# A change to a kernel

A Trainium2 kernel in Tile for eight cores. Each change is traced through the code before it is run; then its result is given, and at the end why.

## The inputs

From the reference program:

~~~python
kernel_name = 'mk_xattn_seq_d2_seqx_r4_8c29da'
~~~

The reference program's inputs, by name, type and shape, before any split over the cores:

~~~text
x: bfloat16 [2, 512, 320]
ctx_768: bfloat16 [2, 1024, 192]
L0_xattn_w_q: bfloat16 [320, 320]
L0_xattn_w_k: bfloat16 [192, 320]
L0_xattn_w_v: bfloat16 [192, 320]
L0_xattn_w_k_dis: bfloat16 [192, 320]
L0_xattn_w_v_dis: bfloat16 [192, 320]
L0_xattn_w_out: bfloat16 [320, 320]
L0_xattn_b_out: bfloat16 [320]
L1_xattn_Wq: bfloat16 [320, 320]
L1_xattn_Wk: bfloat16 [192, 320]
L1_xattn_Wv: bfloat16 [192, 320]
L1_xattn_Wo: bfloat16 [320, 320]
L1_xattn_bo: bfloat16 [320]
~~~

## The kernel

This version passes the check below.

~~~python
import concourse.bass as bass
from concourse import mybir
from concourse.kernels.custom_comms.operand import get_peer_info
from concourse.libnrt import PhysicalAddress, logical_to_physical_core_id
BF = mybir.dt.bfloat16
F32 = mybir.dt.float32
ALU = mybir.AluOpType
ACT = mybir.ActivationFunctionType
PS = bass.MemoryType.PSUM
EC = [(0, 112), (112, 112), (224, 96)]
N_KB = 8
SHIFT = 32.0
def input_shard_spec():
    return {
        "x": ("core_a", ("core_b", "hbm"), None),
        "ctx_768": ("core_a", None, None),
    }
def kernel(tc, ins, outs):
    nc = tc.nc
    out = outs[0]
    x, ctx = ins["x"], ins["ctx_768"]
    with (
        tc.tile_pool(name="const", bufs=1) as cp,
        tc.tile_pool(name="work", bufs=1) as wp,
        tc.tile_pool(name="pt", bufs=4) as ptp,
        tc.tile_pool(name="psS", bufs=2, space=PS) as psS,
        tc.tile_pool(name="psM", bufs=2, space=PS) as psM,
    ):
        x_sb = cp.tile([128, 336], BF, name="x_sb")
        nc.vector.memset(x_sb[:, 320:336], 0.0)
        nc.sync.dma_start(out=x_sb[:, 0:320], in_=x[0, :, :])
        ctx_sb = cp.tile([128, N_KB, 192], BF, name="ctx_sb")
        ctx_v = ctx[0, :, :].rearrange("(b p) c -> p b c", p=128)
        nc.scalar.dma_start(out=ctx_sb[:], in_=ctx_v)
        def load_rows(name, w, eng, cols=320):
            t = cp.tile([112, 3, cols], BF, name=name + "_sb")
            src = w[:, :]
            if cols != 320:
                nc.vector.memset(t[:, :, 320:cols], 0.0)
            eng.dma_start(out=t[:, 0:2, 0:320], in_=src[0:224, :].rearrange("(c p) e -> p c e", p=112))
            eng.dma_start(out=t[0:96, 2, 0:320], in_=src[224:320, :])
            return t
        def load_dc(name, w, eng, cols=320):
            t = cp.tile([96, 2, cols], BF, name=name + "_sb")
            if cols != 320:
                nc.vector.memset(t[:, :, 320:cols], 0.0)
            eng.dma_start(out=t[:, :, 0:320], in_=w[:, :].rearrange("(c p) e -> p c e", p=96))
            return t
        wq0 = load_rows("wq0", ins["L0_xattn_w_q"], nc.sync)
        wkd = load_dc("wkd", ins["L0_xattn_w_k_dis"], nc.scalar)
        wk0 = load_dc("wk0", ins["L0_xattn_w_k"], nc.sync)
        wvd = load_dc("wvd", ins["L0_xattn_w_v_dis"], nc.scalar)
        wv0 = load_dc("wv0", ins["L0_xattn_w_v"], nc.sync)
        wk1 = load_dc("wk1", ins["L1_xattn_Wk"], nc.scalar, cols=384)
        wout = cp.tile([80, 4, 320], BF, name="wout")
        nc.sync.dma_start(out=wout[:], in_=ins["L0_xattn_w_out"][:, :].rearrange("(c p) e -> p c e", p=80))
        wq1 = load_rows("wq1", ins["L1_xattn_Wq"], nc.gpsimd, cols=384)
        wv1 = load_dc("wv1", ins["L1_xattn_Wv"], nc.gpsimd)
        b0 = cp.tile([128, 320], BF, name="b0")
        nc.gpsimd.dma_start(out=b0[:], in_=ins["L0_xattn_b_out"][:].unsqueeze(0).broadcast_to([128, 320]))
        b1 = cp.tile([128, 320], BF, name="b1")
        nc.gpsimd.dma_start(out=b1[:], in_=ins["L1_xattn_bo"][:].unsqueeze(0).broadcast_to([128, 320]))
        wo = cp.tile([128, 3, 320], BF, name="wo")
        w1o = ins["L1_xattn_Wo"]
        nc.gpsimd.dma_start(out=wo[0:64, 0, :], in_=w1o[0:64, :])
        nc.gpsimd.dma_start(out=wo[:, 1:3, :], in_=w1o[64:320, :].rearrange("(c p) e -> p c e", p=128))
        def band(t, nblk, blk, val=1.0):
            extra = [[0, n] for n in t.shape[2:]]
            nc.gpsimd.memset(t[:], val)
            nc.gpsimd.affine_select(out=t[:], in_=t[:], compare_op=ALU.is_ge, fill=0.0, base=0,
                                    pattern=[[-blk, nblk]] + extra, channel_multiplier=1)
            nc.gpsimd.affine_select(out=t[:], in_=t[:], compare_op=ALU.is_ge, fill=0.0, base=blk - 1,
                                    pattern=[[blk, nblk]] + extra, channel_multiplier=-1)
        ident = cp.tile([128, 128], BF, name="ident")
        nc.gpsimd.memset(ident[:], 1.0)
        nc.gpsimd.affine_select(out=ident[:], in_=ident[:], compare_op=ALU.is_equal, fill=0.0, base=0,
                                pattern=[[-1, 128]], channel_multiplier=1)
        mk = cp.tile([80, 2, 48], BF, name="mk")
        band(mk, 2, 40)
        mv = cp.tile([80, 2, 48], BF, name="mv")
        nc.gpsimd.tensor_scalar(mv[:], mk[:], 0.5, None, op0=ALU.mult)
        nc.gpsimd.tensor_copy(mv[:, :, 16:32], mk[:, :, 16:32])
        b16 = cp.tile([96, 6, 16], BF, name="b16")
        band(b16, 6, 16)
        mq = cp.tile([128, 8], F32, name="mq")
        band(mq, 8, 16)
        v_sb = cp.tile([128, N_KB, 20, 17], BF, name="v_sb")
        nc.vector.memset(v_sb[:, :, :, 16:17], 1.0)
        xt = wp.tile([112, 3, 128], BF, name="xt")
        xps = psM.tile([112, 3, 128], BF, name="xps", tag="m")
        for j, (e0, n) in enumerate(EC):
            nc.tensor.transpose(xps[:, j, :], x_sb[:, e0:e0 + 112], ident[:])
        nc.vector.tensor_copy(xt[:], xps[:])
        ctxT = wp.tile([96, 2, 1024], BF, name="ctxT")
        tokT = wp.tile([96, 2, 48], BF, name="tokT")
        for h, kbs in enumerate(([0, 7, 1, 2], [3, 4, 5, 6])):
            cps = psS.tile([96, 4, 2, 128], BF, name="cps", tag="s")
            for i, kb in enumerate(kbs):
                for c in range(2):
                    nc.tensor.transpose(cps[:, i, c, :], ctx_sb[:, kb, c * 96:(c + 1) * 96], ident[:])
            for i, kb in enumerate(kbs):
                eng = nc.vector if i % 2 == 0 else nc.scalar
                (eng.tensor_copy if i % 2 == 0 else eng.copy)(ctxT[:, :, kb * 128:(kb + 1) * 128], cps[:, i, :, :])
            if h == 0:
                nc.gpsimd.tensor_copy(tokT[:, :, 0:16], ctxT[:, :, 0:16])
                nc.gpsimd.tensor_copy(tokT[:, :, 32:48], ctxT[:, :, 16:32])
                nc.gpsimd.tensor_copy(tokT[:, :, 16:32], ctxT[:, :, 1008:1024])
        qps = psM.tile([80, 4, 128], F32, name="qps", tag="m")
        for m in range(4):
            for j, (e0, n) in enumerate(EC):
                nc.tensor.matmul(qps[:, m, :], lhsT=wq0[0:n, j, m * 80:(m + 1) * 80], rhs=xt[0:n, j, :],
                                 start=j == 0, stop=j == 2)
        qt = wp.tile([80, 4, 128], BF, name="qt")
        nc.scalar.copy(qt[:], qps[:])
        def tok_proj(name, wdis, wan, mask):
            ps = psM.tile([80, 4, 48], F32, name=name + "_ps", tag="m")
            for m in range(4):
                cs = slice(m * 80, (m + 1) * 80)
                for w, ts in ((wdis, slice(0, 32)), (wan, slice(32, 48))):
                    for c in range(2):
                        nc.tensor.matmul(ps[:, m, ts], lhsT=w[:, c, cs], rhs=tokT[:, c, ts],
                                         start=c == 0, stop=c == 1)
            bd = wp.tile([80, 4, 2, 48], BF, name=name)
            nc.vector.tensor_tensor(bd[:], ps[:].unsqueeze(2).broadcast_to([80, 4, 2, 48]),
                                    mask[:].unsqueeze(1).broadcast_to([80, 4, 2, 48]), op=ALU.mult)
            return bd
        kbd = tok_proj("kbd", wkd, wk0, mk)
        s0 = psM.tile([96, 4, 128], F32, name="s0", tag="m")
        for m in range(4):
            nc.tensor.matmul(s0[:, m, :], lhsT=kbd[:, m, :, :], rhs=qt[:, m, :], start=True, stop=True)
        e0t = wp.tile([96, 4, 128], BF, name="e0t")
        nc.scalar.activation(e0t[:], s0[:], ACT.Exp, scale=float(40 ** -0.5))
        vbd = tok_proj("vbd", wvd, wv0, mv)
        l0 = psM.tile([96, 4, 128], F32, name="l0", tag="m")
        nc.tensor.matmul(l0[:], lhsT=b16[:], rhs=e0t[:], start=True, stop=True)
        r0 = wp.tile([96, 4, 128], BF, name="r0")
        with nc.allow_low_precision("bf16 softmax normaliser"):
            nc.vector.reciprocal(r0[:], l0[:])
        p0 = wp.tile([96, 4, 128], BF, name="p0")
        nc.vector.tensor_tensor(p0[:], e0t[:], r0[:], op=ALU.mult)
        vw = wp.tile([96, 4, 336], BF, name="vw")
        nc.gpsimd.memset(vw[:, :, 320:336], 0.0)
        for h in range(2):
            vps = psS.tile([96, 2, 512], F32, name="vps", tag="s")
            for i in range(2):
                m = 2 * h + i
                nc.tensor.matmul(vps[:, i, 0:320], lhsT=vbd[:, m, :, :], rhs=wout[:, m, :], start=True, stop=True)
            if h == 0:
                nc.scalar.copy(vw[:, 0:2, 0:320], vps[:, :, 0:320])
            else:
                nc.vector.tensor_copy(vw[:, 2:4, 0:320], vps[:, :, 0:320])
        xb = wp.tile([128, 336], BF, name="xb")
        nc.gpsimd.memset(xb[:, 320:336], 0.0)
        nc.gpsimd.tensor_tensor(xb[:, 0:320], x_sb[:, 0:320], b0[:], op=ALU.add)
        kt = wp.tile([128, 3, 1024], BF, name="kt")
        def k_chunk(m):
            ps = psS.tile([128, 2, 512], F32, name="kps", tag="s")
            for h in range(2):
                for c in range(2):
                    nc.tensor.matmul(ps[:, h, :], lhsT=wk1[:, c, m * 128:(m + 1) * 128],
                                     rhs=ctxT[:, c, h * 512:(h + 1) * 512], start=c == 0, stop=c == 1)
            nc.vector.tensor_copy(kt[:, m, 0:512], ps[:, 0, :])
            if m == 0:
                nc.scalar.copy(kt[:, m, 512:1024], ps[:, 1, :])
            else:
                nc.vector.tensor_copy(kt[:, m, 512:1024], ps[:, 1, :])
        k_chunk(0)
        x1ps = psM.tile([112, 3, 128], F32, name="x1ps", tag="m")
        for j, (e0, n) in enumerate(EC):
            nc.tensor.matmul(x1ps[:, j, :], lhsT=xb[:, e0:e0 + 112], rhs=ident[:], start=True, stop=False)
            for m in range(4):
                nc.tensor.matmul(x1ps[:, j, :], lhsT=vw[:, m, e0:e0 + 112], rhs=p0[:, m, :], start=False, stop=m == 3)
        x1t = wp.tile([112, 3, 128], BF, name="x1t")
        nc.vector.tensor_copy(x1t[:], x1ps[:])
        qbd = wp.tile([128, 5, 4, 128], BF, name="qbd")
        for m in range(3):
            q1 = psM.tile([128, 128], F32, name="q1", tag="m")
            for j, (e0, n) in enumerate(EC):
                nc.tensor.matmul(q1[:], lhsT=wq1[0:n, j, m * 128:(m + 1) * 128], rhs=x1t[0:n, j, :],
                                 start=j == 0, stop=j == 2)
            for hh in range(2 if m < 2 else 1):
                nc.vector.tensor_tensor(qbd[:, 2 * m + hh, :, :], q1[:].unsqueeze(1).broadcast_to([128, 4, 128]),
                                        mq[:, hh * 4:hh * 4 + 4].unsqueeze(2).broadcast_to([128, 4, 128]), op=ALU.mult)
        def v_blocks(kbs):
            ps = psM.tile([128, 512], F32, name="vp1", tag="m")
            (kb,) = kbs
            for c in range(2):
                nc.tensor.matmul(ps[:, 0:320], lhsT=ctxT[:, c, kb * 128:(kb + 1) * 128], rhs=wv1[:, c, :],
                                 start=c == 0, stop=c == 1)
            nc.vector.tensor_copy(v_sb[:, kb, :, 0:16], ps[:, 0:320].rearrange("p (h d) -> p h d", d=16))
        for kb in range(N_KB):
            v_blocks([kb])
        k_chunk(1)
        k_chunk(2)
        x1b = wp.tile([128, 320], F32, name="x1b")
        xbb = wp.tile([128, 320], F32, name="xbb")
        nc.gpsimd.tensor_tensor(xbb[:], xb[:, 0:320], b1[:], op=ALU.add)
        rps = psM.tile([128, 512], F32, name="rps", tag="m")
        for m in range(4):
            nc.tensor.matmul(rps[:, 0:320], lhsT=p0[:, m, :], rhs=vw[:, m, 0:320], start=m == 0, stop=m == 3)
        nc.vector.tensor_tensor(x1b[:], rps[:, 0:320], xbb[:], op=ALU.add)
        units = [(g, kb) for g in range(5) for kb in range(N_KB)]
        o_bf = wp.tile([128, 20, 16], BF, name="o_bf")
        rl = wp.tile([128, 20], F32, name="rl")
        ot = wp.tile([128, 3, 128], BF, name="ot")
        och = [(0, 64), (64, 128), (192, 128)]
        ops = {}
        def finish_group(g):
            o = ops.pop(g)
            nc.vector.reciprocal(rl[:, 4 * g:4 * g + 4], o[:, :, 16])
            nc.vector.tensor_tensor(o_bf[:, 4 * g:4 * g + 4, :], o[:, :, 0:16],
                                    rl[:, 4 * g:4 * g + 4].unsqueeze(2).broadcast_to([128, 4, 16]), op=ALU.mult)
            ch = {0: 0, 2: 1, 4: 2}.get(g)
            if ch is not None:
                c0, n = och[ch]
                t = psM.tile([128, 128], BF, name="otp", tag="m")
                nc.tensor.transpose(t[0:n, :], o_bf[:].rearrange("p h d -> p (h d)")[:, c0:c0 + n], ident[:])
                nc.vector.tensor_copy(ot[0:n, ch, :], t[0:n, :])
        def pv(tile_units, p):
            for i, (g, kb) in enumerate(tile_units):
                if kb == 0:
                    ops[g] = psM.tile([128, 4, 17], F32, name="o_ps", tag="m")
                for j in range(4):
                    nc.tensor.matmul(ops[g][:, j, :], lhsT=p[:, i, j, :], rhs=v_sb[:, kb, 4 * g + j, :],
                                     start=kb == 0 and j == 0, stop=kb == 7 and j == 3, skip_group_check=True)
                if kb == N_KB - 1:
                    finish_group(g)
        sizes = [1] + [3] * 13
        pend = []
        pos = 0
        for n in sizes:
            us = units[pos:pos + n]
            pos += n
            s = psS.tile([128, 3, 4, 128], F32, name="s", tag="s")
            for i, (g, kb) in enumerate(us):
                nc.tensor.matmul(s[:, i, :, :], lhsT=kt[:, g // 2, kb * 128:(kb + 1) * 128], rhs=qbd[:, g, :, :],
                                 start=True, stop=True)
            p = ptp.tile([128, 3, 4, 128], BF, name="p")
            nc.scalar.activation(p[:, 0:n, :, :], s[:, 0:n, :, :], ACT.Exp, scale=0.25, bias=-SHIFT)
            pend.append((us, p))
            if len(pend) > 1:
                pv(*pend.pop(0))
        while pend:
            pv(*pend.pop(0))
        fin = psM.tile([128, 512], F32, name="fin", tag="m")
        for ch, (c0, n) in enumerate(och):
            nc.tensor.matmul(fin[:, 0:320], lhsT=ot[0:n, ch, :], rhs=wo[0:n, ch, :], start=ch == 0, stop=ch == 2)
        mine = wp.tile([128, 320], BF, name="mine")
        nc.vector.tensor_tensor(mine[:], fin[:, 0:320], x1b[:], op=ALU.add)
        every = wp.tile([128, 8, 320], BF, name="every")
        nc.vector.memset(every[:], 0.0)
        out_v = out.rearrange("b (r p) e -> p (b r) e", p=128)
        with tc.collective(replica_groups=[list(range(8))], shared_outs=[every[:]], sems=1) as cc:
            for arm in tc.SwitchCoreId([mybir.EngineType.Pool], n=128):
                rank = arm.logical % 8
                root = arm.logical - rank
                def pa_of(r):
                    return PhysicalAddress.from_phys(
                        logical_to_physical_core_id(root + r, arm.node_id_4, trn_type="TRN2"), node_id=arm.node_id_4)
                if rank == 0:
                    cc.wait_entry_barrier(synchronizes=[every[:]])
                    inc = sum(bin(get_peer_info(pa_of(r), arm.pa).peer_dma_mask).count("1") for r in range(1, 8))
                    cc.wait_inc(cc.sems[0], inc, acquire=[every[:]])
                else:
                    peer = get_peer_info(arm.pa, pa_of(0))
                    cc.remote_dma(every[:, rank, :], mine[:], remote_sem=cc.sems[0], pid=peer.peer_pid,
                                  routing_id=peer.peer_routing_id, dma_engine_mask=peer.peer_dma_mask)
        nc.sync.dma_start(out=out_v[:, 0, :], in_=mine[:])
        nc.scalar.dma_start(out=out_v[:, 1:8, :], in_=every[:, 1:8, :])
~~~

## The check

Each version is built for the chip and then run in the instruction-level simulator with its race detector on. The run must end, and the outputs must be finite and agree with the reference within bounds. A version can fail by a data race, a semaphore race, a deadlock, NaN or inf, wrong values, a read of memory that it has not written, or a refusal by the build. The simulator fills memory that was never written with NaN and refuses most reads of bytes that still belong to an earlier tile. Tile gives a tile its slot at its first write; tiles of one tag take their slots in the order in which the code first writes them, while other ready work may be reordered; a deadlock over slots is found when the kernel is built.

## Change 1, to the kernel above

~~~diff
--- before.py
+++ after.py
@@ -6,6 +6,7 @@
 F32 = mybir.dt.float32
 ALU = mybir.AluOpType
 ACT = mybir.ActivationFunctionType
+ET = mybir.EngineType
 PS = bass.MemoryType.PSUM
 EC = [(0, 112), (112, 112), (224, 96)]
 N_KB = 8
@@ -19,239 +20,320 @@
     nc = tc.nc
     out = outs[0]
     x, ctx = ins["x"], ins["ctx_768"]
+    ctx0 = ctx[0, :, :]
     with (
         tc.tile_pool(name="const", bufs=1) as cp,
         tc.tile_pool(name="work", bufs=1) as wp,
-        tc.tile_pool(name="pt", bufs=4) as ptp,
-        tc.tile_pool(name="psS", bufs=2, space=PS) as psS,
-        tc.tile_pool(name="psM", bufs=2, space=PS) as psM,
+        tc.tile_pool(name="pt", bufs=14) as ptp,
+        tc.manual_schedule(),
     ):
-        x_sb = cp.tile([128, 336], BF, name="x_sb")
-        nc.vector.memset(x_sb[:, 320:336], 0.0)
-        nc.sync.dma_start(out=x_sb[:, 0:320], in_=x[0, :, :])
+        x_sb = cp.tile([128, 320], BF, name="x_sb")
+        tok = cp.tile([128, 192], BF, name="tok")
+        wq0 = cp.tile([112, 3, 320], BF, name="wq0")
+        wkd = cp.tile([96, 2, 320], BF, name="wkd")
+        wk0 = cp.tile([96, 2, 320], BF, name="wk0")
+        wvd = cp.tile([96, 2, 320], BF, name="wvd")
+        wv0 = cp.tile([96, 2, 320], BF, name="wv0")
+        wout = cp.tile([80, 4, 320], BF, name="wout")
         ctx_sb = cp.tile([128, N_KB, 192], BF, name="ctx_sb")
-        ctx_v = ctx[0, :, :].rearrange("(b p) c -> p b c", p=128)
-        nc.scalar.dma_start(out=ctx_sb[:], in_=ctx_v)
-        def load_rows(name, w, eng, cols=320):
-            t = cp.tile([112, 3, cols], BF, name=name + "_sb")
-            src = w[:, :]
-            if cols != 320:
-                nc.vector.memset(t[:, :, 320:cols], 0.0)
-            eng.dma_start(out=t[:, 0:2, 0:320], in_=src[0:224, :].rearrange("(c p) e -> p c e", p=112))
-            eng.dma_start(out=t[0:96, 2, 0:320], in_=src[224:320, :])
-            return t
-        def load_dc(name, w, eng, cols=320):
-            t = cp.tile([96, 2, cols], BF, name=name + "_sb")
-            if cols != 320:
-                nc.vector.memset(t[:, :, 320:cols], 0.0)
+        wk1 = cp.tile([96, 2, 384], BF, name="wk1")
+        wq1 = cp.tile([112, 3, 384], BF, name="wq1")
+        wv1 = cp.tile([96, 2, 320], BF, name="wv1")
+        wo = cp.tile([128, 3, 320], BF, name="wo")
+        b0 = cp.tile([128, 320], BF, name="b0")
+        b1 = cp.tile([128, 320], BF, name="b1")
+        v_sb = cp.tile([128, N_KB, 20, 17], BF, name="v_sb")
+        kbd = cp.tile([80, 4, 2, 48], BF, name="kbd")
+        vbd = cp.tile([80, 4, 2, 48], BF, name="vbd")
+        def rows(eng, t, w):
+            eng.dma_start(out=t[:, 0:2, 0:320], in_=w[0:224, :].rearrange("(c p) e -> p c e", p=112))
+            eng.dma_start(out=t[0:96, 2, 0:320], in_=w[224:320, :])
+        def dcs(eng, t, w):
             eng.dma_start(out=t[:, :, 0:320], in_=w[:, :].rearrange("(c p) e -> p c e", p=96))
-            return t
-        wq0 = load_rows("wq0", ins["L0_xattn_w_q"], nc.sync)
-        wkd = load_dc("wkd", ins["L0_xattn_w_k_dis"], nc.scalar)
-        wk0 = load_dc("wk0", ins["L0_xattn_w_k"], nc.sync)
-        wvd = load_dc("wvd", ins["L0_xattn_w_v_dis"], nc.scalar)
-        wv0 = load_dc("wv0", ins["L0_xattn_w_v"], nc.sync)
-        wk1 = load_dc("wk1", ins["L1_xattn_Wk"], nc.scalar, cols=384)
-        wout = cp.tile([80, 4, 320], BF, name="wout")
+        nc.vector.memset(tok[64:128, :], 0.0)
+        nc.vector.memset(tok[32:64, :], 0.0)
+        nc.sync.dma_start(out=x_sb[:], in_=x[0, :, :])
+        nc.scalar.dma_start(out=tok[0:32, :], in_=ctx0[0:32, :])
+        rows(nc.sync, wq0, ins["L0_xattn_w_q"])
+        nc.scalar.dma_start(out=tok[64:80, :], in_=ctx0[1008:1024, :])
+        dcs(nc.scalar, wkd, ins["L0_xattn_w_k_dis"])
+        dcs(nc.sync, wk0, ins["L0_xattn_w_k"])
+        nc.scalar.preload_act_table_set("natural_log_exp_and_others")
+        dcs(nc.sync, wvd, ins["L0_xattn_w_v_dis"])
+        dcs(nc.sync, wv0, ins["L0_xattn_w_v"])
         nc.sync.dma_start(out=wout[:], in_=ins["L0_xattn_w_out"][:, :].rearrange("(c p) e -> p c e", p=80))
-        wq1 = load_rows("wq1", ins["L1_xattn_Wq"], nc.gpsimd, cols=384)
-        wv1 = load_dc("wv1", ins["L1_xattn_Wv"], nc.gpsimd)
-        b0 = cp.tile([128, 320], BF, name="b0")
-        nc.gpsimd.dma_start(out=b0[:], in_=ins["L0_xattn_b_out"][:].unsqueeze(0).broadcast_to([128, 320]))
-        b1 = cp.tile([128, 320], BF, name="b1")
-        nc.gpsimd.dma_start(out=b1[:], in_=ins["L1_xattn_bo"][:].unsqueeze(0).broadcast_to([128, 320]))
-        wo = cp.tile([128, 3, 320], BF, name="wo")
-        w1o = ins["L1_xattn_Wo"]
-        nc.gpsimd.dma_start(out=wo[0:64, 0, :], in_=w1o[0:64, :])
-        nc.gpsimd.dma_start(out=wo[:, 1:3, :], in_=w1o[64:320, :].rearrange("(c p) e -> p c e", p=128))
-        def band(t, nblk, blk, val=1.0):
-            extra = [[0, n] for n in t.shape[2:]]
-            nc.gpsimd.memset(t[:], val)
-            nc.gpsimd.affine_select(out=t[:], in_=t[:], compare_op=ALU.is_ge, fill=0.0, base=0,
-                                    pattern=[[-blk, nblk]] + extra, channel_multiplier=1)
-            nc.gpsimd.affine_select(out=t[:], in_=t[:], compare_op=ALU.is_ge, fill=0.0, base=blk - 1,
-                                    pattern=[[blk, nblk]] + extra, channel_multiplier=-1)
+        nc.sync.dma_start(out=ctx_sb[:], in_=ctx0.rearrange("(p b) c -> p b c", b=N_KB))
+        dcs(nc.sync, wk1, ins["L1_xattn_Wk"])
+        rows(nc.sync, wq1, ins["L1_xattn_Wq"])
+        dcs(nc.sync, wv1, ins["L1_xattn_Wv"])
         ident = cp.tile([128, 128], BF, name="ident")
         nc.gpsimd.memset(ident[:], 1.0)
         nc.gpsimd.affine_select(out=ident[:], in_=ident[:], compare_op=ALU.is_equal, fill=0.0, base=0,
                                 pattern=[[-1, 128]], channel_multiplier=1)
-        mk = cp.tile([80, 2, 48], BF, name="mk")
-        band(mk, 2, 40)
-        mv = cp.tile([80, 2, 48], BF, name="mv")
-        nc.gpsimd.tensor_scalar(mv[:], mk[:], 0.5, None, op0=ALU.mult)
-        nc.gpsimd.tensor_copy(mv[:, :, 16:32], mk[:, :, 16:32])
-        b16 = cp.tile([96, 6, 16], BF, name="b16")
-        band(b16, 6, 16)
+        mpar = cp.tile([80, 1], F32, name="mpar")
+        nc.gpsimd.memset(mpar[:], 1.0)
+        nc.gpsimd.affine_select(out=mpar[:], in_=mpar[:], compare_op=ALU.is_ge, fill=0.0, base=-40,
+                                pattern=[[0, 1]], channel_multiplier=1)
+        b16 = cp.tile([96, 6], BF, name="b16")
+        nc.gpsimd.memset(b16[:], 2.0)
+        nc.gpsimd.memset(b16[:, 1:2], 1.0)
+        nc.gpsimd.memset(b16[:, 4:5], 1.0)
+        nc.gpsimd.affine_select(out=b16[:], in_=b16[:], compare_op=ALU.is_ge, fill=0.0, base=0,
+                                pattern=[[-16, 6]], channel_multiplier=1)
+        nc.gpsimd.affine_select(out=b16[:], in_=b16[:], compare_op=ALU.is_ge, fill=0.0, base=15,
+                                pattern=[[16, 6]], channel_multiplier=-1)
         mq = cp.tile([128, 8], F32, name="mq")
-        band(mq, 8, 16)
-        v_sb = cp.tile([128, N_KB, 20, 17], BF, name="v_sb")
+        nc.gpsimd.memset(mq[:], 1.0)
+        nc.gpsimd.affine_select(out=mq[:], in_=mq[:], compare_op=ALU.is_ge, fill=0.0, base=0,
+                                pattern=[[-16, 8]], channel_multiplier=1)
+        nc.gpsimd.affine_select(out=mq[:], in_=mq[:], compare_op=ALU.is_ge, fill=0.0, base=15,
+                                pattern=[[16, 8]], channel_multiplier=-1)
+        inv = cp.tile([128, 128], BF, name="inv")
+        nc.gpsimd.memset(inv[:], 1.0 / 128)
+        nc.gpsimd.dma_start(out=b0[:], in_=ins["L0_xattn_b_out"][:].unsqueeze(0).broadcast_to([128, 320]))
+        nc.gpsimd.dma_start(out=b1[:], in_=ins["L1_xattn_bo"][:].unsqueeze(0).broadcast_to([128, 320]))
+        w1o = ins["L1_xattn_Wo"]
+        nc.gpsimd.dma_start(out=wo[0:64, 0, :], in_=w1o[0:64, :])
+        nc.gpsimd.dma_start(out=wo[:, 1:3, :], in_=w1o[64:320, :].rearrange("(c p) e -> p c e", p=128))
+        nc.vector.memset(kbd[:], 0.0)
+        nc.vector.memset(vbd[:], 0.0)
+        nc.vector.memset(wk1[:, :, 320:384], 0.0)
+        nc.vector.memset(wq1[:, :, 320:384], 0.0)
         nc.vector.memset(v_sb[:, :, :, 16:17], 1.0)
         xt = wp.tile([112, 3, 128], BF, name="xt")
-        xps = psM.tile([112, 3, 128], BF, name="xps", tag="m")
-        for j, (e0, n) in enumerate(EC):
-            nc.tensor.transpose(xps[:, j, :], x_sb[:, e0:e0 + 112], ident[:])
-        nc.vector.tensor_copy(xt[:], xps[:])
+        tokT = wp.tile([96, 2, 48], BF, name="tokT")
+        qt = wp.tile([80, 4, 128], BF, name="qt")
+        e0t = wp.tile([96, 4, 128], BF, name="e0t")
+        r0 = wp.tile([128, 4, 6], BF, name="r0")
+        r16 = wp.tile([128, 4, 6, 16], BF, name="r16")
+        p0 = wp.tile([96, 4, 128], BF, name="p0")
+        vw = wp.tile([96, 4, 320], BF, name="vw")
         ctxT = wp.tile([96, 2, 1024], BF, name="ctxT")
-        tokT = wp.tile([96, 2, 48], BF, name="tokT")
-        for h, kbs in enumerate(([0, 7, 1, 2], [3, 4, 5, 6])):
-            cps = psS.tile([96, 4, 2, 128], BF, name="cps", tag="s")
-            for i, kb in enumerate(kbs):
+        kt = wp.tile([128, 3, 1024], BF, name="kt")
+        x1t = wp.tile([112, 3, 128], BF, name="x1t")
+        qbd = wp.tile([128, 5, 4, 128], BF, name="qbd")
+        x1b = wp.tile([128, 320], F32, name="x1b")
+        def k1_mm(ps, m, h):
+            for c in range(2):
+                nc.tensor.matmul(ps[:], lhsT=wk1[:, c, m * 128:(m + 1) * 128],
+                                 rhs=ctxT[:, c, h * 512:(h + 1) * 512], start=c == 0, stop=c == 1)
+        def q1_mm(ps, m):
+            for j, (e0, n) in enumerate(EC):
+                nc.tensor.matmul(ps[:, 0:128], lhsT=wq1[0:n, j, m * 128:(m + 1) * 128], rhs=x1t[0:n, j, :],
+                                 start=j == 0, stop=j == 2)
+        def qbd_half(eng, ps, g, j0):
+            hh = g % 2
+            if eng is nc.scalar:
+                for j in (j0, j0 + 1):
+                    nc.scalar.mul(qbd[:, g, j, :], ps[:, 0:128], mq[:, hh * 4 + j:hh * 4 + j + 1])
+            else:
+                eng.tensor_tensor(qbd[:, g, j0:j0 + 2, :], ps[:, 0:128].unsqueeze(1).broadcast_to([128, 2, 128]),
+                                  mq[:, hh * 4 + j0:hh * 4 + j0 + 2].unsqueeze(2).broadcast_to([128, 2, 128]),
+                                  op=ALU.mult)
+        def ctx_tr(ps, h):
+            for i in range(4):
                 for c in range(2):
-                    nc.tensor.transpose(cps[:, i, c, :], ctx_sb[:, kb, c * 96:(c + 1) * 96], ident[:])
-            for i, kb in enumerate(kbs):
-                eng = nc.vector if i % 2 == 0 else nc.scalar
-                (eng.tensor_copy if i % 2 == 0 else eng.copy)(ctxT[:, :, kb * 128:(kb + 1) * 128], cps[:, i, :, :])
-            if h == 0:
-                nc.gpsimd.tensor_copy(tokT[:, :, 0:16], ctxT[:, :, 0:16])
-                nc.gpsimd.tensor_copy(tokT[:, :, 32:48], ctxT[:, :, 16:32])
-                nc.gpsimd.tensor_copy(tokT[:, :, 16:32], ctxT[:, :, 1008:1024])
-        qps = psM.tile([80, 4, 128], F32, name="qps", tag="m")
-        for m in range(4):
+                    nc.tensor.transpose(ps[:, c, i, :], ctx_sb[:, 4 * h + i, c * 96:(c + 1) * 96], ident[:])
+        with tc.tile_pool(name="psF", bufs=8, space=PS) as psF:
+            def bank(shape, dt=F32):
+                return psF.tile(shape, dt, name="f", tag="f")
+            xps = bank([112, 3, 128], BF)
             for j, (e0, n) in enumerate(EC):
-                nc.tensor.matmul(qps[:, m, :], lhsT=wq0[0:n, j, m * 80:(m + 1) * 80], rhs=xt[0:n, j, :],
-                                 start=j == 0, stop=j == 2)
-        qt = wp.tile([80, 4, 128], BF, name="qt")
-        nc.scalar.copy(qt[:], qps[:])
-        def tok_proj(name, wdis, wan, mask):
-            ps = psM.tile([80, 4, 48], F32, name=name + "_ps", tag="m")
+                nc.tensor.transpose(xps[0:n, j, :], x_sb[:, e0:e0 + n], ident[:])
+            nc.vector.tensor_copy(xt[:, 0:2, :], xps[:, 0:2, :])
+            nc.scalar.copy(xt[0:96, 2, :], xps[0:96, 2, :])
+            tps = bank([96, 2, 128], BF)
+            for c in range(2):
+                nc.tensor.transpose(tps[:, c, :], tok[:, c * 96:(c + 1) * 96], ident[:])
+            nc.vector.tensor_copy(tokT[:, :, 0:16], tps[:, :, 0:16])
+            nc.vector.tensor_copy(tokT[:, :, 16:32], tps[:, :, 64:80])
+            nc.vector.tensor_copy(tokT[:, :, 32:48], tps[:, :, 16:32])
+            for hf in range(2):
+                qps = bank([80, 2, 128])
+                for i in range(2):
+                    m = 2 * hf + i
+                    for j, (e0, n) in enumerate(EC):
+                        nc.tensor.matmul(qps[:, i, :], lhsT=wq0[0:n, j, m * 80:(m + 1) * 80], rhs=xt[0:n, j, :],
+                                         start=j == 0, stop=j == 2)
+                if hf == 0:
+                    nc.scalar.copy(qt[:, 0:2, :], qps[:])
+                else:
+                    nc.vector.tensor_copy(qt[:, 2:4, :], qps[:])
+            def tok_proj(wdis, wan):
+                ps = bank([80, 4, 48])
+                for w, ts in ((wdis, slice(0, 32)), (wan, slice(32, 48))):
+                    for m in range(4):
+                        for c in range(2):
+                            nc.tensor.matmul(ps[:, m, ts], lhsT=w[:, c, m * 80:(m + 1) * 80], rhs=tokT[:, c, ts],
+                                             start=c == 0, stop=c == 1)
+                return ps
+            kps = tok_proj(wkd, wk0)
+            nc.scalar.copy(kbd[0:40, :, 0, :], kps[0:40])
+            nc.vector.tensor_scalar(kbd[:, :, 1, :], kps[:], mpar[:], None, op0=ALU.mult)
+            vps = tok_proj(wvd, wv0)
+            nc.vector.tensor_scalar(vbd[:, :, 1, :], vps[:], mpar[:], None, op0=ALU.mult)
+            nc.vector.tensor_copy(vbd[0:40, :, 0, :], vps[0:40])
+            lps, s0 = [], []
+            for hf in range(2):
+                s = bank([96, 2, 128])
+                for i in range(2):
+                    m = 2 * hf + i
+                    nc.tensor.matmul(s[:, i, :], lhsT=kbd[:, m, :, :], rhs=qt[:, m, :], start=True, stop=True)
+                nc.scalar.activation(e0t[:, 2 * hf:2 * hf + 2, :], s[:], ACT.Exp, scale=float(40 ** -0.5))
+            vws = []
+            def vw_mm(m):
+                ps = bank([96, 320])
+                nc.tensor.matmul(ps[:], lhsT=vbd[:, m, :, :], rhs=wout[:, m, :], start=True, stop=True)
+                vws.append(ps)
+            vw_mm(0)
+            vw_mm(1)
+            nc.vector.tensor_copy(vw[:, 0, :], vws[0][:])
+            l = bank([128, 4, 6])
+            for hf in range(2):
+                for i in range(2):
+                    m = 2 * hf + i
+                    nc.tensor.matmul(l[:, m, :], lhsT=e0t[:, m, :], rhs=b16[:], start=True, stop=True)
+                with nc.allow_low_precision("bf16 softmax normaliser"):
+                    nc.vector.reciprocal(r0[:, 2 * hf:2 * hf + 2, :], l[:, 2 * hf:2 * hf + 2, :])
+                nc.vector.tensor_copy(r16[:, 2 * hf:2 * hf + 2, :, :],
+                                      r0[:, 2 * hf:2 * hf + 2, :].unsqueeze(3).broadcast_to([128, 2, 6, 16]))
+            nc.scalar.copy(vw[:, 1, :], vws[1][:])
+            vw_mm(2)
+            vw_mm(3)
+            for hf in range(2):
+                rb = bank([96, 2, 128])
+                for i in range(2):
+                    m = 2 * hf + i
+                    nc.tensor.matmul(rb[:, i, :], lhsT=r16[:, m, :, :],
+                                     rhs=ident[:], start=True, stop=True)
+                nc.vector.tensor_tensor(p0[:, 2 * hf:2 * hf + 2, :], e0t[:, 2 * hf:2 * hf + 2, :], rb[:], op=ALU.mult)
+            nc.scalar.copy(vw[:, 2, :], vws[2][:])
+            nc.scalar.copy(vw[:, 3, :], vws[3][:])
+            cps = bank([96, 2, 4, 128], BF)
+            ctx_tr(cps, 0)
+            nc.scalar.copy(ctxT[:, 0, 0:512], cps[:, 0, :, :])
+            nc.vector.tensor_copy(ctxT[:, 1, 0:512], cps[:, 1, :, :])
+            x1ps = bank([112, 3, 128])
+            for j, (e0, n) in enumerate(EC):
+                nc.tensor.matmul(x1ps[0:n, j, :], lhsT=x_sb[:, e0:e0 + n], rhs=ident[:], start=j == 0, stop=False,
+                                 skip_group_check=True)
+                nc.tensor.matmul(x1ps[0:n, j, :], lhsT=b0[:, e0:e0 + n], rhs=inv[:], start=False, stop=False,
+                                 skip_group_check=True)
             for m in range(4):
-                cs = slice(m * 80, (m + 1) * 80)
-                for w, ts in ((wdis, slice(0, 32)), (wan, slice(32, 48))):
-                    for c in range(2):
-                        nc.tensor.matmul(ps[:, m, ts], lhsT=w[:, c, cs], rhs=tokT[:, c, ts],
-                                         start=c == 0, stop=c == 1)
-            bd = wp.tile([80, 4, 2, 48], BF, name=name)
-            nc.vector.tensor_tensor(bd[:], ps[:].unsqueeze(2).broadcast_to([80, 4, 2, 48]),
-                                    mask[:].unsqueeze(1).broadcast_to([80, 4, 2, 48]), op=ALU.mult)
-            return bd
-        kbd = tok_proj("kbd", wkd, wk0, mk)
-        s0 = psM.tile([96, 4, 128], F32, name="s0", tag="m")
-        for m in range(4):
-            nc.tensor.matmul(s0[:, m, :], lhsT=kbd[:, m, :, :], rhs=qt[:, m, :], start=True, stop=True)
-        e0t = wp.tile([96, 4, 128], BF, name="e0t")
-        nc.scalar.activation(e0t[:], s0[:], ACT.Exp, scale=float(40 ** -0.5))
-        vbd = tok_proj("vbd", wvd, wv0, mv)
-        l0 = psM.tile([96, 4, 128], F32, name="l0", tag="m")
-        nc.tensor.matmul(l0[:], lhsT=b16[:], rhs=e0t[:], start=True, stop=True)
-        r0 = wp.tile([96, 4, 128], BF, name="r0")
-        with nc.allow_low_precision("bf16 softmax normaliser"):
-            nc.vector.reciprocal(r0[:], l0[:])
-        p0 = wp.tile([96, 4, 128], BF, name="p0")
-        nc.vector.tensor_tensor(p0[:], e0t[:], r0[:], op=ALU.mult)
-        vw = wp.tile([96, 4, 336], BF, name="vw")
-        nc.gpsimd.memset(vw[:, :, 320:336], 0.0)
-        for h in range(2):
-            vps = psS.tile([96, 2, 512], F32, name="vps", tag="s")
-            for i in range(2):
-                m = 2 * h + i
-                nc.tensor.matmul(vps[:, i, 0:320], lhsT=vbd[:, m, :, :], rhs=wout[:, m, :], start=True, stop=True)
-            if h == 0:
-                nc.scalar.copy(vw[:, 0:2, 0:320], vps[:, :, 0:320])
-            else:
-                nc.vector.tensor_copy(vw[:, 2:4, 0:320], vps[:, :, 0:320])
-        xb = wp.tile([128, 336], BF, name="xb")
-        nc.gpsimd.memset(xb[:, 320:336], 0.0)
-        nc.gpsimd.tensor_tensor(xb[:, 0:320], x_sb[:, 0:320], b0[:], op=ALU.add)
-        kt = wp.tile([128, 3, 1024], BF, name="kt")
-        def k_chunk(m):
-            ps = psS.tile([128, 2, 512], F32, name="kps", tag="s")
-            for h in range(2):
+                for j, (e0, n) in enumerate(EC):
+                    nc.tensor.matmul(x1ps[0:n, j, :], lhsT=vw[:, m, e0:e0 + n], rhs=p0[:, m, :], start=False,
+                                     stop=m == 3 and j == 2, skip_group_check=True)
+            kp = bank([128, 512])
+            k1_mm(kp, 0, 0)
+            nc.vector.tensor_copy(x1t[:, 0:2, :], x1ps[:, 0:2, :])
+            nc.scalar.copy(x1t[0:96, 2, :], x1ps[0:96, 2, :])
+            nc.scalar.copy(kt[:, 0, 0:512], kp[:])
+            q1 = bank([128, 128])
+            q1_mm(q1, 0)
+            qbd_half(nc.vector, q1, 0, 0)
+            qbd_half(nc.scalar, q1, 0, 2)
+            qbd_half(nc.vector, q1, 1, 0)
+            qbd_half(nc.vector, q1, 1, 2)
+        with (
+            tc.tile_pool(name="psS", bufs=2, space=PS, reuse_waits="tile") as psS,
+            tc.tile_pool(name="psO", bufs=1, space=PS, reuse_waits="tile") as psO,
+            tc.tile_pool(name="psM", bufs=1, space=PS, reuse_waits="tile") as psM,
+        ):
+            def mbank(shape, dt=F32):
+                return psM.tile(shape, dt, name="m", tag="m")
+            def ctx_half(c):
+                ps = mbank([96, 4, 128], BF)
+                for i in range(4):
+                    nc.tensor.transpose(ps[:, i, :], ctx_sb[:, 4 + i, c * 96:(c + 1) * 96], ident[:])
+                nc.vector.tensor_copy(ctxT[:, c, 512:1024], ps[:])
+            def k_half(m, h):
+                ps = mbank([128, 512])
+                k1_mm(ps, m, h)
+                nc.vector.tensor_copy(kt[:, m, h * 512:(h + 1) * 512], ps[:])
+            def v_block(kb):
+                ps = mbank([128, 320])
                 for c in range(2):
-                    nc.tensor.matmul(ps[:, h, :], lhsT=wk1[:, c, m * 128:(m + 1) * 128],
-                                     rhs=ctxT[:, c, h * 512:(h + 1) * 512], start=c == 0, stop=c == 1)
-            nc.vector.tensor_copy(kt[:, m, 0:512], ps[:, 0, :])
-            if m == 0:
-                nc.scalar.copy(kt[:, m, 512:1024], ps[:, 1, :])
-            else:
-                nc.vector.tensor_copy(kt[:, m, 512:1024], ps[:, 1, :])
-        k_chunk(0)
-        x1ps = psM.tile([112, 3, 128], F32, name="x1ps", tag="m")
-        for j, (e0, n) in enumerate(EC):
-            nc.tensor.matmul(x1ps[:, j, :], lhsT=xb[:, e0:e0 + 112], rhs=ident[:], start=True, stop=False)
-            for m in range(4):
-                nc.tensor.matmul(x1ps[:, j, :], lhsT=vw[:, m, e0:e0 + 112], rhs=p0[:, m, :], start=False, stop=m == 3)
-        x1t = wp.tile([112, 3, 128], BF, name="x1t")
-        nc.vector.tensor_copy(x1t[:], x1ps[:])
-        qbd = wp.tile([128, 5, 4, 128], BF, name="qbd")
-        for m in range(3):
-            q1 = psM.tile([128, 128], F32, name="q1", tag="m")
-            for j, (e0, n) in enumerate(EC):
-                nc.tensor.matmul(q1[:], lhsT=wq1[0:n, j, m * 128:(m + 1) * 128], rhs=x1t[0:n, j, :],
-                                 start=j == 0, stop=j == 2)
-            for hh in range(2 if m < 2 else 1):
-                nc.vector.tensor_tensor(qbd[:, 2 * m + hh, :, :], q1[:].unsqueeze(1).broadcast_to([128, 4, 128]),
-                                        mq[:, hh * 4:hh * 4 + 4].unsqueeze(2).broadcast_to([128, 4, 128]), op=ALU.mult)
-        def v_blocks(kbs):
-            ps = psM.tile([128, 512], F32, name="vp1", tag="m")
-            (kb,) = kbs
-            for c in range(2):
-                nc.tensor.matmul(ps[:, 0:320], lhsT=ctxT[:, c, kb * 128:(kb + 1) * 128], rhs=wv1[:, c, :],
-                                 start=c == 0, stop=c == 1)
-            nc.vector.tensor_copy(v_sb[:, kb, :, 0:16], ps[:, 0:320].rearrange("p (h d) -> p h d", d=16))
-        for kb in range(N_KB):
-            v_blocks([kb])
-        k_chunk(1)
-        k_chunk(2)
-        x1b = wp.tile([128, 320], F32, name="x1b")
-        xbb = wp.tile([128, 320], F32, name="xbb")
-        nc.gpsimd.tensor_tensor(xbb[:], xb[:, 0:320], b1[:], op=ALU.add)
-        rps = psM.tile([128, 512], F32, name="rps", tag="m")
-        for m in range(4):
-            nc.tensor.matmul(rps[:, 0:320], lhsT=p0[:, m, :], rhs=vw[:, m, 0:320], start=m == 0, stop=m == 3)
-        nc.vector.tensor_tensor(x1b[:], rps[:, 0:320], xbb[:], op=ALU.add)
-        units = [(g, kb) for g in range(5) for kb in range(N_KB)]
-        o_bf = wp.tile([128, 20, 16], BF, name="o_bf")
-        rl = wp.tile([128, 20], F32, name="rl")
-        ot = wp.tile([128, 3, 128], BF, name="ot")
-        och = [(0, 64), (64, 128), (192, 128)]
-        ops = {}
-        def finish_group(g):
-            o = ops.pop(g)
-            nc.vector.reciprocal(rl[:, 4 * g:4 * g + 4], o[:, :, 16])
-            nc.vector.tensor_tensor(o_bf[:, 4 * g:4 * g + 4, :], o[:, :, 0:16],
-                                    rl[:, 4 * g:4 * g + 4].unsqueeze(2).broadcast_to([128, 4, 16]), op=ALU.mult)
-            ch = {0: 0, 2: 1, 4: 2}.get(g)
-            if ch is not None:
-                c0, n = och[ch]
-                t = psM.tile([128, 128], BF, name="otp", tag="m")
-                nc.tensor.transpose(t[0:n, :], o_bf[:].rearrange("p h d -> p (h d)")[:, c0:c0 + n], ident[:])
-                nc.vector.tensor_copy(ot[0:n, ch, :], t[0:n, :])
-        def pv(tile_units, p):
-            for i, (g, kb) in enumerate(tile_units):
-                if kb == 0:
-                    ops[g] = psM.tile([128, 4, 17], F32, name="o_ps", tag="m")
-                for j in range(4):
-                    nc.tensor.matmul(ops[g][:, j, :], lhsT=p[:, i, j, :], rhs=v_sb[:, kb, 4 * g + j, :],
-                                     start=kb == 0 and j == 0, stop=kb == 7 and j == 3, skip_group_check=True)
-                if kb == N_KB - 1:
-                    finish_group(g)
-        sizes = [1] + [3] * 13
-        pend = []
-        pos = 0
-        for n in sizes:
-            us = units[pos:pos + n]
-            pos += n
-            s = psS.tile([128, 3, 4, 128], F32, name="s", tag="s")
-            for i, (g, kb) in enumerate(us):
-                nc.tensor.matmul(s[:, i, :, :], lhsT=kt[:, g // 2, kb * 128:(kb + 1) * 128], rhs=qbd[:, g, :, :],
-                                 start=True, stop=True)
-            p = ptp.tile([128, 3, 4, 128], BF, name="p")
-            nc.scalar.activation(p[:, 0:n, :, :], s[:, 0:n, :, :], ACT.Exp, scale=0.25, bias=-SHIFT)
-            pend.append((us, p))
-            if len(pend) > 1:
+                    nc.tensor.matmul(ps[:], lhsT=ctxT[:, c, kb * 128:(kb + 1) * 128], rhs=wv1[:, c, :],
+                                     start=c == 0, stop=c == 1)
+                nc.vector.tensor_copy(v_sb[:, kb, :, 0:16], ps[:].rearrange("p (h d) -> p h d", d=16))
+            def q_chunk(m):
+                ps = mbank([128, 128])
+                q1_mm(ps, m)
+                for g in ((2, 3) if m == 1 else (4,)):
+                    qbd_half(nc.vector, ps, g, 0)
+                    qbd_half(nc.vector, ps, g, 2)
+            def residual():
+                ps = mbank([128, 320])
+                nc.tensor.matmul(ps[:], lhsT=ident[:], rhs=x_sb[:], start=True, stop=False)
+                nc.tensor.matmul(ps[:], lhsT=inv[:], rhs=b0[:], start=False, stop=False)
+                nc.tensor.matmul(ps[:], lhsT=inv[:], rhs=b1[:], start=False, stop=False)
+                for m in range(4):
+                    nc.tensor.matmul(ps[:], lhsT=p0[:, m, :], rhs=vw[:, m, :], start=False, stop=m == 3)
+                nc.vector.tensor_copy(x1b[:], ps[:])
+            side = [
+                [lambda: ctx_half(0), lambda: ctx_half(1), lambda: k_half(0, 1)],
+                [lambda: v_block(0), lambda: v_block(1), lambda: v_block(2)],
+                [lambda: v_block(3), lambda: v_block(4), lambda: v_block(5)],
+                [lambda: v_block(6), lambda: v_block(7), lambda: k_half(1, 0)],
+                [lambda: q_chunk(1)],
+                [lambda: k_half(1, 1), lambda: residual()],
+                [lambda: q_chunk(2)],
+                [lambda: k_half(2, 0), lambda: k_half(2, 1)],
+            ]
+            units = [(g, kb) for g in range(5) for kb in range(N_KB)]
+            o_bf = wp.tile([128, 20, 16], BF, name="o_bf")
+            rl = wp.tile([128, 20], F32, name="rl")
+            ot = wp.tile([128, 3, 128], BF, name="ot")
+            och = [(0, 64), (64, 128), (192, 128)]
+            o = psO.tile([128, 20, 17], F32, name="o")
+            def finish_group(g):
+                hs = slice(4 * g, 4 * g + 4)
+                nc.vector.reciprocal(rl[:, hs], o[:, hs, 16])
+                nc.vector.tensor_tensor(o_bf[:, hs, :], o[:, hs, 0:16],
+                                        rl[:, hs].unsqueeze(2).broadcast_to([128, 4, 16]), op=ALU.mult)
+                ch = {0: 0, 2: 1, 4: 2}.get(g)
+                if ch is not None:
+                    c0, n = och[ch]
+                    t = mbank([128, 128], BF)
+                    nc.tensor.transpose(t[0:n, :], o_bf[:].rearrange("p h d -> p (h d)")[:, c0:c0 + n], ident[:])
+                    nc.vector.tensor_copy(ot[0:n, ch, :], t[0:n, :])
+            def pv(tile_units, p):
+                for i, (g, kb) in enumerate(tile_units):
+                    for j in range(4):
+                        nc.tensor.matmul(o[:, 4 * g + j, :], lhsT=p[:, i, j, :], rhs=v_sb[:, kb, 4 * g + j, :],
+                                         start=g == 0 and kb == 0 and j == 0, stop=kb == 7 and j == 3,
+                                         skip_group_check=True)
+                    if kb == N_KB - 1:
+                        finish_group(g)
+            sizes = [1] + [3] * 13
+            pend = []
+            pos = 0
+            for t, n in enumerate(sizes):
+                us = units[pos:pos + n]
+                pos += n
+                s = psS.tile([128, 3, 4, 128], F32, name="s", tag="s")
+                for i, (g, kb) in enumerate(us):
+                    nc.tensor.matmul(s[:, i, :, :], lhsT=kt[:, g // 2, kb * 128:(kb + 1) * 128], rhs=qbd[:, g, :, :],
+                                     start=True, stop=True)
+                p = ptp.tile([128, 3, 4, 128], BF, name="p")
+                nc.scalar.activation(p[:, 0:n, :, :], s[:, 0:n, :, :], ACT.Exp, scale=0.25, bias=-SHIFT)
+                pend.append((us, p))
+                for f in side[t] if t < len(side) else ():
+                    f()
+                while len(pend) > (1 if t > 4 else 5 - t if t > 2 else 9):
+                    pv(*pend.pop(0))
+            while pend:
                 pv(*pend.pop(0))
-        while pend:
-            pv(*pend.pop(0))
-        fin = psM.tile([128, 512], F32, name="fin", tag="m")
-        for ch, (c0, n) in enumerate(och):
-            nc.tensor.matmul(fin[:, 0:320], lhsT=ot[0:n, ch, :], rhs=wo[0:n, ch, :], start=ch == 0, stop=ch == 2)
-        mine = wp.tile([128, 320], BF, name="mine")
-        nc.vector.tensor_tensor(mine[:], fin[:, 0:320], x1b[:], op=ALU.add)
+            fin = mbank([128, 320])
+            for ch, (c0, n) in enumerate(och):
+                nc.tensor.matmul(fin[:], lhsT=ot[0:n, ch, :], rhs=wo[0:n, ch, :], start=ch == 0, stop=ch == 2)
+            mine = wp.tile([128, 320], BF, name="mine")
+            nc.vector.tensor_tensor(mine[:], fin[:], x1b[:], op=ALU.add)
         every = wp.tile([128, 8, 320], BF, name="every")
-        nc.vector.memset(every[:], 0.0)
+        nc.gpsimd.memset(every[:], 0.0)
         out_v = out.rearrange("b (r p) e -> p (b r) e", p=128)
         with tc.collective(replica_groups=[list(range(8))], shared_outs=[every[:]], sems=1) as cc:
-            for arm in tc.SwitchCoreId([mybir.EngineType.Pool], n=128):
+            for arm in tc.SwitchCoreId([ET.Pool], n=128):
                 rank = arm.logical % 8
                 root = arm.logical - rank
                 def pa_of(r):
~~~

### Trace

1. Hunks in order.
 - `ET = mybir.EngineType` is a new alias, used once in `SwitchCoreId`.
 - `pt` gets 14 buffers and `tc.manual_schedule()` is entered.
 - The loads are rewritten. A small `tok` tile holds 32+16 context rows, and `ctx_sb` is loaded as "(p b) c".
 - The masks become `mpar` and a weighted `b16` [96,6], and `inv` = 1/128 is new.
 - Layer 0 runs in pool `psF`: 8 one-bank slots, tag "f".
 - Layer 1 runs in `psS` (2×3 banks), `psO` (1) and `psM` (1).
 - `side` spreads context, k, v, q and residual work over the score loop.
 - `o` is one tile for all 20 heads.
 - `every` is zeroed on GpSimd.

2. Tokens. `tok[0:32]` holds context rows 0–31, and `tok[64:80]` holds rows 1008–1023. The zero fills cover 32–63 and 64–127; the overlap of the latter with the DMA is ordered by dependency tracking. All 128 rows are therefore written before the transpose. The copies give `tokT` 0:16 = rows 0–15, 16:32 = rows 1008–1023 and 32:48 = rows 16–31. The old `tokT` had the same content.

3. Is the factor 0.5 of the removed `mv` lost? `b16` holds 2.0 in columns 0, 2, 3, 5 and 1.0 in columns 1, 4. The bands keep 0 ≤ p−16j ≤ 15. So `l` is twice the sum for token blocks 0 and 2 of each head and once the sum for block 1. Its reciprocal carries 0.5 exactly where `mv` did. The factor moved from v into p0, and the product is unchanged.

4. Head masks. `mpar` is p−40 ≥ 0, hence 1 for rows 40–79. `kbd[:, :, 1, :]` gets kps·mpar and `kbd[0:40, :, 0, :]` gets kps. Rows 40–79 of half 0 come from `nc.vector.memset(kbd[:], 0.0)`, and `vbd` is treated alike. The lhsT is [80,2,48], giving 96 output rows.

5. Normaliser shapes. lhsT `e0t[:, m, :]` [96,128] with rhs [96,6] gives [128,6]. `r16` repeats each value 16 times, so lhsT [128,96] against `ident` gives [96,128], the layout of `e0t`. The multiply reads one PSUM input (`rb`) and one SBUF input, which the Trainium skill's PSUM page allows. Reciprocal to bf16 stays under `allow_low_precision`.

6. `psF` tiles by first write: xps, tps, qps twice, kps, vps and s twice fill the eight slots; then vw0, vw1, l, vw2, vw3, rb twice, cps, x1ps, kp and q1 each take a slot that has come free. Could a reuse wait on something queued later? If the slots come free in the order of first writes, x1ps needs vw0's copy, emitted before `l`; kp needs vw1's copy, emitted before vw_mm(2); q1 needs `l`'s reciprocals. Every reader precedes the reuse in program order, so no wait cycle forms.

7. Could the single `start` in `x1ps` lose a partial sum? By the PSUM page, first_mm clears the bits of the whole bank on the written quadrants. j=0 writes 112 partitions, so all four quadrants are cleared. The first writes of j=1 and j=2 find clear bits and overwrite; the b0 matmul and the four vw matmuls add. Rows 96–111 of j=2 are not written, and the copy reads `x1ps[0:96, 2, :]`. The users of `x1t` and `xt` read 0:n, so no NaN row is read.

8. Bias. 128 rows of b0 times 1/128 sum to b0, exactly scaled. In `residual`, ident·x + b0 + b1 + p0·vw equals the old `rps + xbb`. `wq1` and `wk1` columns 320:384 are memset over all rows.

9. Context permutation. Block b now holds tokens 8p+b. Keys and values both come from `ctxT` with the same kb, so softmax and sum are unaffected. `cps` is 2·4·128·2 = 2048 bytes, one bank. `ctxT[:, 0, 0:512]` takes `cps[:, 0, :, :]`: 512 elements on both sides, but [96,512] against [96,4,128]. Whether the builder demands equal ranks is not printed; `ctx_half` has the same form. This stays as residual risk.

10. Two engines read one bank in xps, kps, x1ps, cps and q1 (ScalarE and VectorE). The skill page makes that a collision if simultaneous. Tile serialises same-bank pairs of different engines within a tensor, and nothing printed disables that; `reuse_waits="tile"` concerns slot reuse, with its exact meaning not shown.

11. Second phase. Banks 6+1+1 = 8, after `psF` closes. Loop trips:
 - t=0: unit (0,0) needs kt columns 0–127, written before. Side 0 then makes the second ctx half and k_half(0,1).
 - t=1: kb 1–3, inside the first half.
 - t=2: kb 4–6, after k_half(0,1).
 - t=3: units 7–9, g=1, with qbd done in the first phase.
 - t=6: units 16–18, g=2. k_half(1,0) came at t=3, q_chunk(1) at t=4 and k_half(1,1) at t=5.
 - t=11: units 31–33, g=4. q_chunk(2) came at t=6 and k_half(2,·) at t=7.

12. `pv` starts at t=3: four pending drop to two, popping units 0–3. v blocks 0–7 were emitted by side 3 just before. At t=4 three drop to one. The last tiles leave by the final `while`. Fourteen p tiles meet 14 buffers, so none is reused; 14·3072 = 43008 bytes per partition, with the other tiles small against the usable space.

13. `o` is 20·17·4 = 1360 bytes, one bank. Its only start is g=0, kb=0, j=0; each later head's columns begin with clear bits and overwrite, then add. finish_group reads g's columns while later matmuls target the same bank; bank-level tracking orders the two.

14. `psM` has one slot. Every tile's readers are emitted before the next `mbank`, and the transpose in finish_group waits on VectorE work that waits only on earlier matmuls. No cycle is visible. finish_group's `t` is local, so the loop's `t` survives.

15. `every` memset on Pool precedes the collective, whose `shared_outs=[every[:]]` names it. Pool order alone would not order the Q7 cores; the tracked dependency must, and `wait_entry_barrier(synchronizes=[every[:]])` still declares it. The stores are unchanged.

16. New calls: `scalar.mul` with a [128,1] fp32 scale is a legal ACTIVATE operand. `preload_act_table_set` names a set with exp; its builder behaviour is not printed, nor is that of `manual_schedule`.

17. Weighing: arithmetic, bits, slots and order all close. The riskiest new access is the shared bank `o`, closed by `start=g == 0 and kb == 0 and j == 0` and the bank tracker. What remains is a refusal over shapes or options, or a race around the Pool memset. The forecast is a pass.

Verdict before the run: it passes the check (chance of passing: 80 in 100).

### Result

The version passed the check.

## Why change 1 passed

A near version was refused by the build:

~~~text
AssertionError: matmul: the stationary operand (lhsT) lowers to [[24, 128], [1, 6], [0, 16]], which must be a [K, M] pattern with exactly one free dimension (got 3 dims including the partition dim); slice or rearrange lhsT so its free dims merge (the compiler back end: "RHS AP can only have one free dimension")
~~~

From that version to this one:

~~~diff
--- before.py
+++ after.py
@@ -106,4 +106,5 @@
         e0t = wp.tile([96, 4, 128], BF, name="e0t")
         r0 = wp.tile([128, 4, 6], BF, name="r0")
+        r16 = wp.tile([128, 4, 6, 16], BF, name="r16")
         p0 = wp.tile([96, 4, 128], BF, name="p0")
         vw = wp.tile([96, 4, 320], BF, name="vw")
@@ -195,4 +196,6 @@
                 with nc.allow_low_precision("bf16 softmax normaliser"):
                     nc.vector.reciprocal(r0[:, 2 * hf:2 * hf + 2, :], l[:, 2 * hf:2 * hf + 2, :])
+                nc.vector.tensor_copy(r16[:, 2 * hf:2 * hf + 2, :, :],
+                                      r0[:, 2 * hf:2 * hf + 2, :].unsqueeze(3).broadcast_to([128, 2, 6, 16]))
             nc.scalar.copy(vw[:, 1, :], vws[1][:])
             vw_mm(2)
@@ -202,5 +205,5 @@
                 for i in range(2):
                     m = 2 * hf + i
-                    nc.tensor.matmul(rb[:, i, :], lhsT=r0[:, m, :].unsqueeze(2).broadcast_to([128, 6, 16]),
+                    nc.tensor.matmul(rb[:, i, :], lhsT=r16[:, m, :, :],
                                      rhs=ident[:], start=True, stop=True)
                 nc.vector.tensor_tensor(p0[:, 2 * hf:2 * hf + 2, :], e0t[:, 2 * hf:2 * hf + 2, :], rb[:], op=ALU.mult)
~~~

The near version broke where it expanded the reciprocals from six token blocks to the 96 rows of `p0`. `r0` holds, per query row, 4×6 values, and the matmul with `ident` needs each value repeated 16 times on its stationary side.

The near version put the repeat in the operand itself: `lhsT=r0[:, m, :].unsqueeze(2).broadcast_to([128, 6, 16])`. The message shows it lowering to `[[24, 128], [1, 6], [0, 16]]`. The step-0 dimension cannot merge with the step-1 dimension, so two free dimensions remain. The deciding rule, that lhsT must be a [K, M] pattern with one free dimension, comes from the message.

This version materialises the repeat. `nc.vector.tensor_copy(r16[:, 2 * hf:2 * hf + 2, :, :], ...)` reads the broadcast as a VectorE input and stores real bytes. Then `lhsT=r16[:, m, :, :]` has steps 16 and 1 over counts 6 and 16, which merge into one run of 96. `kbd[:, m, :, :]` merges likewise: 2×48 is 96 contiguous elements.

The values hold too. `b16` carries 2.0 in columns 0, 2, 3 and 5 and 1.0 in columns 1 and 4, so the reciprocal supplies the 0.5 that `mv` used to hold.

The trace in hindsight. The forecast was right. Step 5 came closest: it gave `r16` as "[128,96]" against `ident`, but did not test whether 6×16 merges into one free dimension, the rule that refused the near version.

Step 11 has two false labels. "units 7–9, g=1": unit 7 is g=0, kb=7; only 8 and 9 are g=1. "units 31–33, g=4": unit 31 is g=3, kb=7; only 32 and 33 are g=4. Its order conclusions stand. Two smaller slips change nothing: step 1 puts layer 1 in `psS`, `psO` and `psM`, but its first key half `kp` and first query chunk `q1` run in `psF`; and step 12's "last tiles" are one tile, since each trip after t=3 leaves one pending.

The pass settles for this build the copy of [96,512] against [96,4,128] in step 9, and that the unprinted `preload_act_table_set`, `manual_schedule` and `reuse_waits` options are accepted. Steps 9, 10 and 16 left those behaviours open. Step 15's ordering of the Pool memset also passed the race detector; no chip run is shown.

To carry over. When a change feeds a broadcast or multi-dimensional view to a matmul as lhsT, write out its steps and counts and check that the free dimensions merge into one; a step-0 repeat inside it does not merge, while a copied-out tile does.
